# A change to a kernel

A Trainium2 kernel in raw Bass for eight cores. Each change is traced through the code before it is run; then its result is given, and at the end why.

## The inputs

From the reference program:

~~~python
kernel_name = 'mk_seq_postln_d1_jaxref_r8_28b925'
_drawn_inputs = setup_inputs
def setup_inputs(seed: int=0):
    np.random.seed(seed)
    _w = jnp.asarray
    def _L0_attn_setup():
        import math
        import jax, jax.numpy as jnp
        import numpy as np
        B, T, C, H = (8, 128, 128, 16)
        HD = C // H
        key = jax.random.key(seed)
        ks = jax.random.split(key, 7)
        return {'x': jax.random.normal(ks[0], (B, T, C), dtype=jnp.float32), 'Wattn': jax.random.normal(ks[1], (C, 3 * C), dtype=jnp.float32) * 0.02, 'battn': jax.random.normal(ks[2], (3 * C,), dtype=jnp.float32) * 0.02, 'Wproj': jax.random.normal(ks[3], (C, C), dtype=jnp.float32) * 0.02, 'bproj': jax.random.normal(ks[4], (C,), dtype=jnp.float32) * 0.02, 'embk': jax.random.normal(ks[5], (T, HD), dtype=jnp.float32) * 0.02, 'embv': jax.random.normal(ks[6], (T, HD), dtype=jnp.float32) * 0.02}
    _L0_attn_in = _L0_attn_setup()
    def _L0_ffn_setup():
        import jax, jax.numpy as jnp
        import numpy as np
        B, S, H, I, E_ROUTED, TOP_K = (8, 256, 128, 256, 8, 2)
        def _expert(x, Wg, Wu, Wd):
            return jax.nn.silu(x @ Wg.T) * (x @ Wu.T) @ Wd.T
        key = jax.random.key(seed)
        ks = jax.random.split(key, 9)
        s = 0.02
        return {'x': jax.random.normal(ks[0], (B, S, H), dtype=jnp.float32), 'Wg_s': jax.random.normal(ks[1], (I, H), dtype=jnp.float32) * s, 'Wu_s': jax.random.normal(ks[2], (I, H), dtype=jnp.float32) * s, 'Wd_s': jax.random.normal(ks[3], (H, I), dtype=jnp.float32) * s, 'Wg': jax.random.normal(ks[4], (E_ROUTED, I, H), dtype=jnp.float32) * s, 'Wu': jax.random.normal(ks[5], (E_ROUTED, I, H), dtype=jnp.float32) * s, 'Wd': jax.random.normal(ks[6], (E_ROUTED, H, I), dtype=jnp.float32) * s, 'Wr': jax.random.normal(ks[7], (E_ROUTED, H), dtype=jnp.float32) * s, 'rb': jnp.zeros((E_ROUTED,), dtype=jnp.float32)}
    _L0_ffn_in = _L0_ffn_setup()
    _d = {'L0_attn_x': _L0_attn_in['x'], 'L0_attn_Wattn': _L0_attn_in['Wattn'], 'L0_attn_battn': _L0_attn_in['battn'], 'L0_attn_Wproj': _L0_attn_in['Wproj'], 'L0_attn_bproj': _L0_attn_in['bproj'], 'L0_attn_embk': _L0_attn_in['embk'], 'L0_attn_embv': _L0_attn_in['embv'], 'L0_ffn_Wg_s': _L0_ffn_in['Wg_s'], 'L0_ffn_Wu_s': _L0_ffn_in['Wu_s'], 'L0_ffn_Wd_s': _L0_ffn_in['Wd_s'], 'L0_ffn_Wg': _L0_ffn_in['Wg'], 'L0_ffn_Wu': _L0_ffn_in['Wu'], 'L0_ffn_Wd': _L0_ffn_in['Wd'], 'L0_ffn_Wr': _L0_ffn_in['Wr'], 'L0_ffn_rb': _L0_ffn_in['rb']}
    _x0 = _d['L0_attn_x']
    _d['L0_attn_x'] = jax.random.normal(jax.random.fold_in(jax.random.key(seed), 1), (16, 256, 128), dtype=_x0.dtype)
    del _x0
    return _d
def setup_inputs(seed=0):
    import zlib
    import numpy as np
    out = dict(_drawn_inputs(seed))
    spreads = {'L0_ffn_rb': (0.0, 0.8)}
    factors = {'L0_attn_Wattn': 7.242,
     'L0_attn_battn': 8.0,
     'L0_attn_Wproj': 6.179,
     'L0_attn_bproj': 2.747,
     'L0_attn_embk': 8.0,
     'L0_attn_embv': 8.0,
     'L0_ffn_Wg_s': 6.703,
     'L0_ffn_Wu_s': 6.509,
     'L0_ffn_Wd_s': 6.449,
     'L0_ffn_Wg': 8.0,
     'L0_ffn_Wu': 8.0,
     'L0_ffn_Wd': 8.0,
     'L0_ffn_Wr': 8.0}
    for name, (base, spread) in spreads.items():
        noise = np.random.default_rng([zlib.crc32(name.encode()), seed]).standard_normal(out[name].shape)
        drawn = base * np.exp(spread * noise) if base else spread * noise
        out[name] = jnp.asarray(drawn.astype(out[name].dtype))
    for name, factor in factors.items():
        out[name] = (out[name] * factor).astype(out[name].dtype)
    return out
~~~

## The kernel

This version passes the check below. Parts that the changes do not touch are left out, as marked.

~~~python
from contextlib import ExitStack
import concourse.bass as bass
from concourse import mybir
ALU = mybir.AluOpType
ACT = mybir.ActivationFunctionType
AX = mybir.AxisListType
F32 = mybir.dt.float32
F16 = mybir.dt.float16
BF16 = mybir.dt.bfloat16
I32 = mybir.dt.int32
CORES = 8
P = 128
EPS = 1e-5
H = 16
class LayerNorm:
    STEPS = 10
    ROOT_BITS = float(0x5f3759df - (1 << 22))
    def __init__(self, sb, name, rows):
        self.rows = rows
        self.stats = sb(name + "_stats", [P, rows, 6], F32)
        self.mean_var = sb(name + "_mean_var", [P, rows, 2], F32)
        work = sb(name + "_work", [P, 4, rows], F32)
        self.half, self.root, self.prod, self.square = (work[:, i, :] for i in range(4))
    def before(self, step):
        made = [self.rows, self.rows, 1, 1, 1, 1, 1, 2, 2, 1]
        return sum(made[:step])
    def count(self):
        return self.before(self.STEPS)
# ... lines 29 to 52 left out
        for to in (w.root, w.prod):
# ... lines 54 to 61 left out
def layer_norm_apply(nc, dve, root_ready, value, dst, src, w, done):
    dve.wait_ge(root_ready, value)
    for i in range(w.rows):
        nc.vector.tensor_scalar(dst[:, i, :], src[:, i, :], w.mean_var[:, i, 0:1], w.root[:, i:i + 1], ALU.subtract,
                                ALU.mult).then_inc(done, 1)
def attention_and_experts(nc, x, first, Wkv, xT1, bv, Wp, bp, ekrows, evrows, Wup, Wdn, WrT, rb,
                          ident_in, masks_in, quad_mask_in, pair_mask_in, seld_in, causal_in, tri_in, out):
    B, T, C = x.shape
    D = C // H
    REL = T - P
    G = T // 8
    PAIRS = G // 2
    SCALE = 1.0 / float(D) ** 0.5
    QUADS = H // 4
    E1, I = Wup.shape[1], Wup.shape[3]
    E = E1 - 1
    TILES = B * T // P
    CH = T // P
    TOK = T
    UNITS = 2 * E1
    SUMS = E1 * CH
    RANK = 5
    THIRDS = 3
    THIRD = E1 // THIRDS
    LAG, KEPT = 4, 10
    HELD = 5
    FLUSH = 1
    assert B == 2 and C == P and T == 2 * P and D == 8 and I == 2 * P
    ctx = ExitStack()
    with ctx:
        def sem(name):
            return ctx.enter_context(nc.semaphore(name))
        def sb(name, shape, dt):
            return ctx.enter_context(nc.sbuf_tensor(name, shape, dt))
# ... lines 96 to 139 left out
        causal_sel = sb("causal_sel", [P, P + 32], BF16)
        warm = sb("warm", [P, P], BF16)
        ESW = T + 8
        ek32 = sb("ek32", [P, ESW], F32)
        ekh = sb("ekh", [P, ESW], F16)
        ekl = sb("ekl", [P, ESW], F16)
        evw = sb("evw", [P, 2, 16, 8, D], F32)
        xTb = [first_in[:, 0:T], sb("xTb1", [P, T], F32)]
        xb = [sb(f"xb{m}", [P, 2, C], F32) for m in range(B)]
        qs = [sb(f"qs{m}", [P, 2, T], F16) for m in range(B)]
        qbd = sb("qbd", [P, 2, G, P], F16)
        quads = sb("quads", [P, QUADS * (G * 32 + 2 * T)], F16)
        q_quad = quads[:, 0:QUADS * G * 32].rearrange("p (q g c) -> p q g c", q=QUADS, g=G)
        q_spread, k_spread = (quads[:, at:at + QUADS * T].rearrange("p (q t) -> p q t", q=QUADS)
                              for at in (QUADS * G * 32, QUADS * (G * 32 + T)))
        GOWN = [G // 2, G]
        q_by_place = [sb(f"q_by_place{m}", [P, 2, 8, GOWN[m], 2], F16) for m in range(B)]
        q_own = [sb(f"q_own{m}", [P, H, GOWN[m], 2], F16) for m in range(B)]
        q2 = [sb(f"q2_{m}", [P, G, P], F16) for m in range(B)]
        ks = [sb(f"ks{m}", [P, 2, T], F16) for m in range(B)]
        v1 = [sb(f"v1_{m}", [P, 2, H, 32], F32) for m in range(B)]
        nmax = sb("nmax", [P, G], F32)
        WB = [P * (g // (G // 2) + 1) for g in range(G)]
        PB = [sum(WB[:g]) for g in range(G)]
        prob = sb("prob", [P, sum(WB)], F32)
        pt = sb("pt", [P, (G + G // 2) * P], F32)
        pt0, pt1 = pt[:, 0:G * P], pt[:, G * P:(G + G // 2) * P]
        z1 = sb("z1", [P, H // 4, T], F32)
        z2 = sb("z2", [P, H, 2 * 4, 8], F32)
        S = [ctx.enter_context(nc.psum_tensor(f"S{i}", [P, 512], F32)) for i in range(4)]
        TB = [ctx.enter_context(nc.psum_tensor(f"TB{i}", [P, 512], F32)) for i in range(3)]
        XB = ctx.enter_context(nc.psum_tensor("XB", [P, 512], F32))
        by_unit = qbd[:, :, :, :].rearrange("p a g c -> p (a g c)").bitcast(F32)
        acc = [by_unit[:, TOK * c:TOK * (c + 1)].rearrange("p (i c) -> p i c", i=CH) for c in range(0, 2)]
        res = [by_unit[:, TOK * c:TOK * (c + 1)].rearrange("p (i c) -> p i c", i=CH) for c in range(2, 4)]
        sg = [by_unit[:, TOK * i:TOK * (i + 1)] for i in range(4, 4 + HELD)]
        hid = [by_unit[:, TOK * i:TOK * (i + 1)] for i in range(4 + HELD, 4 + 2 * HELD)]
        hidh, hidl = ([quads[:, TOK * i:TOK * (i + 1)] for i in range(at, at + KEPT)] for at in (0, KEPT))
        SEL = TB + [XB]
        GU, DB = TB + S[0:2], S[2:4]
        rows = XB[:, 0:2 * C].rearrange("p (i c) -> p i c", i=2)
        LG = XB[:, T:T + TILES * E]
        qd = [nc.dram_tensor(f"qd{m}", [H, 2, D, 8, 2 * GOWN[m]], F16, kind="Internal").ap() for m in range(B)]
        qk_by_channel = [nc.dram_tensor(f"{name}_by_channel", [2, P, T], F16, kind="Internal").ap() for name in "qk"]
        y1d = [nc.dram_tensor(f"y1d{n}", [H // 4, P, T], F32, kind="Internal").ap() for n in range(B)]
        rdend = [nc.dram_tensor(f"rdend{n}", [H, T], F32, kind="Internal").ap() for n in range(B)]
        Z2_ROW = H * 2 * 4 * 8
        Y2_BLOCK = 32 * Z2_ROW + 4 * 8
        y2d = [nc.dram_tensor(f"y2d{n}", [4, Y2_BLOCK], F32, kind="Internal").ap() for n in range(B)]
        def by_channel(n):
            src = y1d[n][0, 0, 0:1]
            return bass.AP(tensor=src.tensor, offset=src.offset, ap=[[T, D], [32 * T, H], [1, T]])
        def own_windows(n, a, half):
            src = y2d[n][2 * a, 4 * 8 * half:4 * 8 * half + 1]
            return bass.AP(tensor=src.tensor, offset=src.offset, ap=[[2 * 4 * 8, D * H], [D * Z2_ROW + 8, 8], [1, 8]])
        def by_window(y):
            return y[:, :].rearrange("p (w a j) -> p a w j", a=2, j=8)
        def turned_windows(y):
            return y[:, :].rearrange("p (a w j) -> p a w j", a=2, j=8)
# ... lines 199 to 226 left out
        qhi_done = sem("qhi_done")
        qlo_done = sem("qlo_done")
        khi_done = sem("khi_done")
        klo_done = sem("klo_done")
        v_ready = sem("v_ready")
        v_done = sem("v_done")
        qbdh_v = sem("qbdh_by_vector")
        qbdl_v = sem("qbdl_by_vector")
        quad_v = sem("quads_by_vector")
        q_quad_spill = sem("q_quad_spill")
# ... lines 237 to 243 left out
        sel_ready = sem("sel_ready")
        sel_done = sem("sel_done")
        q2_done = sem("q2_done")
        score_ready = sem("score_ready")
        max_done = sem("max_done")
# ... lines 249 to 293 left out
        ORDER = [15, 14, 13, 12, 11, 10, 1, 0, 9, 8, 3, 2, 7, 6, 5, 4]
        assert sorted(ORDER) == list(range(PAIRS))
        def bank(o, n):
            return S[(o + 2 * n) % 4]
        GROUPS = [(28, 1), (28, 0), (24, 1), (24, 0), (20, 1), (20, 0), (0, 0), (16, 1), (16, 0), (4, 0), (12, 0),
                  (8, 0)]
        SLOT = [[4, 5, 6, 7, 8, 9, 10, 11, 12, 13, None, None], [3, 4, 5, 6, 8, 9, 10, 11, 12, 13, None, None]]
        NG = len(GROUPS)
        PT1_LAST = 7
        BY_DVE = [[2, 4, 7, 9], [1, 3, 4, 5, 7, 9, 10]]
        BY_ACT = [[i for i in range(NG) if i not in by_dve] for by_dve in BY_DVE]
        Y_ORDER = list(range(4))
        Y_ACT = Y_ORDER[0::2]
        Y_DVE = Y_ORDER[1::2]
        GP = G // 4
        PIECES = [3, 2, 0, 1]
        PIECE_AT = [0, 4, 6, 12]
        def count(g, gs):
            return sum(1 for j in gs if j <= g)
        def y_bank(i, n):
            if i < 2:
                return bank(i, n)
            return bank(2 + i % 2, n) if n else TB[i % 2]
        def y_ready_wait(eng, n, i):
            eng.wait_ge(y_ready, n * len(Y_ORDER) + Y_ORDER.index(i) + 1)
        def y_out_wait(eng, n, i):
            if i in Y_ACT:
                eng.wait_ge(y_out_a, n * len(Y_ACT) + Y_ACT.index(i) + 1)
            else:
                eng.wait_ge(y_out_v, n * len(Y_DVE) + Y_DVE.index(i) + 1)
        def group_out_wait(eng, n, g):
            done, by = (tr_out_a, BY_ACT) if g in BY_ACT[n] else (tr_out_v, BY_DVE)
            eng.wait_ge(done, sum(map(len, by[:n])) + count(g, by[n]))
        def spare_unit(n):
            return {B * E1 - 3: B * UNITS - HELD, B * E1 - 2: B * UNITS - HELD + 1}.get(n)
        def down_bank(n):
            spare = spare_unit(n)
            return DB[n % 2] if spare is None else GU[spare % HELD]
        def by_head(part, g0, groups):
            return (qbd[:, part, g0:g0 + groups, :].rearrange("p g (h t) -> p g h t", h=H),
                    qs[0][:, part, 8 * g0:8 * (g0 + groups)].rearrange("p (g t) -> p g t", t=8).unsqueeze(2)
                    .broadcast_to([P, groups, H, 8]),
                    masks[:, 0, :].rearrange("p (h t) -> p h t", h=H).unsqueeze(1).broadcast_to([P, groups, H, 8]))
        def by_place(m, a):
            to = q_by_place[m][:, a, :, :, :]
            words = 2 * GOWN[m]
            return bass.AP(tensor=to.tensor, offset=to.offset, ap=[to.ap[0], [2 * words, 4], [words + 1, 2], [2, GOWN[m]]])
        def by_token(m, p):
            to = q2[m][:, :, :].rearrange("p g c -> p (g c)").bitcast(I32).rearrange("p (g h k) -> p g h k", g=G, h=H)
            own = q_own[m][:, :, :, :].rearrange("p h g s -> p (h g s)").bitcast(I32).rearrange("p (h g) -> p g h", h=H)
            at = slice(p * GP, (p + 1) * GP)
            return (to[:, at, :, :], own[:, at, :].unsqueeze(3).broadcast_to([P, GP, H, 4]),
                    pair_mask[:, :].unsqueeze(1).unsqueeze(1).broadcast_to([P, GP, H, 4]))
        def by_quad_head(quad):
            return (q_quad[:, quad, :, :].rearrange("p g (h t) -> p g h t", t=8),
                    q_spread[:, quad, :].rearrange("p (g t) -> p g t", t=8).unsqueeze(2).broadcast_to([P, G, 4, 8]),
                    quad_mask[:, :].rearrange("p (h t) -> p h t", t=8).unsqueeze(1).broadcast_to([P, G, 4, 8]))
        def normalise(ops, eng, n):
            eng.wait_ge(y1_back[n], 32)
            eng.wait_ge(y2_back[n], 4 * 16)
            ops.tensor_tensor(turned_windows(yT2[n]), by_window(yT1[n]), turned_windows(yT2[n]),
                              ALU.add).then_inc(ysum_done[n], 1)
            eng.wait_ge(ysum_done[n], 1)
            ops.tensor_tensor(by_window(yT1[n]), turned_windows(yT2[n]), by_window(rden[n]),
                              ALU.mult).then_inc(yT_done[n], 1)
# ... lines 359 to 361 left out
            def spill_q(m):
                for a in range(2):
                    sp.wait_ge(q_placed[m], a + 1)
                    sp.dma_start(qd[m][:, a].rearrange("h d r w -> h d (r w)"),
                                 q_by_place[m][:, a, :, :, :].rearrange("p r g s -> p (r g s)")).then_inc(q_spill[m], 16)
            def fetch_own_q(m):
                sp.wait_ge(q_spill[m], 32)
                sp.dma_start(q_own[m][:, :, :, :].rearrange("p h g s -> p h (g s)"),
                             qd[m].rearrange("h a d r w -> (a d r) h w")).then_inc(q_own_in[m], 16)
            def spill_quads(i, part_done, src, spilled):
                sp.wait_ge(*part_done)
                sp.dma_start(qk_by_channel[i].rearrange("a c t -> c a t"), src[:, :, :]).then_inc(spilled, 16)
            def spread_quads(i, parts, dst, spilled, landed):
                sp.wait_ge(spilled, 16)
                for part, a in enumerate(parts):
                    sp.dma_start(dst[32 * part:32 * part + 32, :, :],
                                 qk_by_channel[i][a].rearrange("(q c) t -> c q t", q=QUADS)).then_inc(landed, 16)
            def spill_y1(n):
                y_out_wait(sp, n, 0)
                y_out_wait(sp, n, 1)
                sp.dma_start(y1d[n].rearrange("j p t -> p j t"), z1[:, :, :]).then_inc(y1_spill[n], 16)
            def back_y1(n):
                sp.wait_ge(y1_spill[n], 16)
                sp.dma_start(yT1[n][:, :], by_channel(n)).then_inc(y1_back[n], 16)
            def spill_rden(n):
                sp.wait_ge(sums_out, n + 1)
                sp.dma_start(rdend[n].rearrange("h (g t) -> g h t", t=8),
                             sums_turned[n][:, :].rearrange("g (h t) -> g h t", t=8)).then_inc(rden_spill[n], 16)
            def spread_rden(n):
                sp.wait_ge(rden_spill[n], 16)
                sp.dma_start(rden[n][:, :], rdend[n].unsqueeze(0).broadcast_to([D, H, T])).then_inc(y1_back[n], 16)
            def spill_y2(n):
                y_out_wait(sp, n, 2)
                y_out_wait(sp, n, 3)
                for quad in range(4):
                    at = slice(32 * quad, 32 * quad + 32)
                    sp.dma_start(y2d[n][quad, 0:32 * Z2_ROW].rearrange("(p f) -> p f", p=32),
                                 z2[at, :, :, :].rearrange("p h w j -> p (h w j)")).then_inc(y2_spill[n][quad // 2], 16)
            def back_y2(n):
                for a in range(2):
                    sp.wait_ge(y2_spill[n][a], 32)
                    for half in range(2):
                        at = P * a + T // 4 * half
                        sp.dma_start(yT2[n][:, at:at + T // 4].rearrange("p (w j) -> p w j", j=8),
                                     own_windows(n, a, half)).then_inc(y2_back[n], 16)
            def load_xb(n):
                sp.dma_start(xb[n][:, :, :], x[n].rearrange("(i p) c -> p i c", p=P)).then_inc(xb_in[n], 16)
# ... lines 409 to 453 left out
        def _(pool):
# ... lines 455 to 462 left out
            def residual(n):
                pool.wait_ge(xb_in[n], 16)
                nc.gpsimd.tensor_tensor(xpb[n][:, :, :], xb[n][:, :, :],
                                        bp_bc[:, :].unsqueeze(1).broadcast_to([P, 2, C]), ALU.add).then_inc(xpb_done, 1)
            def third_of(w, i):
                mine = w[:, THIRD * i:THIRD * i + THIRD]
                return mine.rearrange("p e c -> p (e c)") if len(w.shape) == 3 else mine.rearrange("p e a c -> p (e a c)")
            def weights(i, gates_and_ups, downs):
                if i < 2 * THIRDS:
                    return third_of(gates_and_ups[:, i % 2, :, :], i // 2)
                return third_of(downs, i - 2 * THIRDS)
            def load_weights(i):
                if i:
                    pool.wait_ge(w32_in[i - 1], 16)
                if i >= 2 * THIRDS:
                    pool.wait_ge(w_lo_done, i - 2 * THIRDS + 1)
                at = THIRD * (i // 2 if i < 2 * THIRDS else i - 2 * THIRDS)
                mine = Wup[i % 2, at:at + THIRD, :, :] if i < 2 * THIRDS else Wdn[at:at + THIRD, :, :]
                pool.dma_start(w32[:, i % (2 * THIRDS), :].rearrange("p (e c) -> p e c", e=THIRD),
                               mine.rearrange("e p c -> p e c")).then_inc(w32_in[i], 16)
            def split_weights(i):
                hi, lo = weights(i, wuph, wdnh), weights(i, wupl, wdnl)
                whole = w32[:, i % (2 * THIRDS), :]
                pool.wait_ge(w32_in[i], 16)
                nc.gpsimd.tensor_copy(hi, whole).then_inc(w_hi_done, 1)
                pool.wait_ge(w_hi_done, i + 1)
                nc.gpsimd.tensor_tensor(lo, whole, hi, ALU.subtract).then_inc(w_lo_done, 1)
            pool.wait_ge(xT_in[1], 16)
            for i in range(2 * THIRDS):
                load_weights(i)
            pool.wait_ge(bp_in, 16)
            residual(0)
            pool.wait_ge(q2_done, 2 + len(PIECES))
            for i in range(2 * THIRDS):
                split_weights(i)
                if i in (THIRDS - 1, 2 * THIRDS - 2):
                    load_weights(2 * THIRDS + (i > THIRDS))
                if i == 2 * THIRDS - 2:
                    pool.wait_ge(router_in, 3 * 16)
                    nc.gpsimd.tensor_copy(wrh[:, :], wr32[:, :]).then_inc(wr_done, 1)
                    residual(1)
                    pool.wait_ge(wr_done, 1)
                    nc.gpsimd.tensor_tensor(wrl[:, :], wr32[:, :], wrh[:, :], ALU.subtract).then_inc(wr_done, 1)
            load_weights(3 * THIRDS - 1)
            pool.wait_ge(x1_done, 2)
            split_weights(2 * THIRDS)
            split_weights(2 * THIRDS + 1)
            def low(n):
                pool.wait_ge(hi_done, n + 1)
                nc.gpsimd.tensor_tensor(hidl[n % KEPT][:, :], hid[n % HELD][:, :], hidh[n % KEPT][:, :],
                                        ALU.subtract).then_inc(lo_done, 1)
            for n in range(B * UNITS):
# ... lines 515 to 517 left out
                if n == 2 * PROJECT_AT - 4:
                    normalise(nc.gpsimd, pool, 1)
        @block.tensor
        def _(pe):
            def keep_warm(times):
                for _ in range(times):
                    nc.tensor.matmul(TB[2][:, 0:P], warm[:, :], warm[:, :], start=True, stop=True)
            def project_q(m, bank_):
                pe.wait_ge(xT_in[m], 16)
                nc.tensor.matmul(bank_, wq, xTb[m][:, :], start=True, stop=True).then_inc(q_ready, 1)
            def project_k(m, bank_):
                pe.wait_ge(wk_scaled, 1)
                nc.tensor.matmul(bank_, wk, xTb[m][:, :], start=True, stop=True).then_inc(k_ready, 1)
            def project_v(m, bank_):
                for i in range(2):
                    last = nc.tensor.matmul(bank_[:, C * i:C * i + C], xTb[m][:, P * i:P * i + P], wv, start=True,
                                            stop=True)
                last.then_inc(v_ready, 1)
            def select(s):
                g = G - 4 * (s + 1)
                if s == 3:
                    pe.wait_ge(qlo_done, 2)
                    pe.wait_ge(klo_done, 2)
                for a in range(2):
                    pe.wait_ge((qbdh_v, qbdl_v)[a], min(s, 2) + 1)
                    last = nc.tensor.matmul(SEL[s][64 * a:64 * a + 64, :], seld[:, :],
                                            qbd[:, a, g:g + 4, :].rearrange("p g c -> p (g c)"),
                                            start=True, stop=True, tile_position=(0, 64 * a))
                last.then_inc(sel_ready, 1)
            def by_head_wait(n, o):
                if n == 0 and o in PIECE_AT[2:]:
                    pe.wait_ge(qbdh_v, PIECE_AT.index(o) + 2)
                    pe.wait_ge(qbdl_v, PIECE_AT.index(o) + 2)
                elif n and o == 0:
                    pe.wait_ge(quad_v, QUADS)
                    pe.wait_ge(k_spread_in, 4 * 16)
            def by_token_wait(n, o):
                if n == 0 and o == 0:
                    pe.wait_ge(ek_ready, 3)
                    pe.wait_ge(causal_ready, 16)
                if n == 0 and o in (0, 2, 4, 8):
                    pe.wait_ge(sel_done, (0, 2, 4, 8).index(o) + 1)
                if o in PIECE_AT:
                    i = PIECE_AT.index(o)
                    if n or i >= 2:
                        pe.wait_ge(q2_done, 2 + i + 1 if n else i - 1)
            def scores(n, o):
                j = ORDER[o]
                by_head_wait(n, o)
                if o >= 4:
                    pe.wait_ge(exp_done, n * PAIRS + o - 3)
                elif n and o < 2:
                    pe.wait_ge(exp_done, n * PAIRS - 1 + o)
                elif n:
                    y_out_wait(pe, n - 1, o - 2)
                elif o == 2:
                    pe.wait_ge(v_done, 1)
                W2 = 16 * (j + 1)
                s0 = max(0, 16 * j - REL)
                if n == 0:
                    for a in range(2):
                        out_ = bank(o, n)[:, 256 * a:256 * a + W2]
                        qh, ql = qbd[:, 0, 2 * j + a, :], qbd[:, 1, 2 * j + a, :]
                        nc.tensor.matmul(out_, qh, ks[n][:, 0, 0:W2], start=(a == 0), stop=False, skip_group_check=True)
                        nc.tensor.matmul(out_, ql, ks[n][:, 0, 0:W2], start=False, stop=False, skip_group_check=True)
                    if o == 0:
                        pe.wait_ge(klo_done, n + 1)
                    for a in range(2):
                        nc.tensor.matmul(bank(o, n)[:, 256 * a:256 * a + W2], qbd[:, 0, 2 * j + a, :],
                                         ks[n][:, 1, 0:W2], start=False, stop=False, skip_group_check=True)
                else:
                    for a in range(2):
                        for quad in range(QUADS):
                            at = slice(32 * quad, 32 * quad + 32)
                            nc.tensor.matmul(bank(o, n)[at, 256 * a:256 * a + W2], q_quad[:, quad, 2 * j + a, :],
                                             k_spread[:, quad, 0:W2], start=(a == 0), stop=False,
                                             skip_group_check=True, tile_position=(0, 32 * quad))
                by_token_wait(n, o)
                for a in range(2):
                    g = 2 * j + a
                    out_ = bank(o, n)[:, 256 * a:256 * a + W2]
                    qr = q2[n][:, g, :]
                    off = T - 8 - 8 * g
                    nc.tensor.matmul(out_[:, s0:W2], qr, ekh[:, off + s0:off + W2], start=False, stop=False,
                                     skip_group_check=True)
                    nc.tensor.matmul(out_[:, s0:W2], qr, ekl[:, off + s0:off + W2], start=False, stop=False,
                                     skip_group_check=True)
                nc.tensor.matmul(bank(o, n)[:, :].rearrange("p (a w) -> p a w", a=2)[:, :, W2 - 16:W2],
                                 causal_sel[:, 0:P], causal_sel[:, P:P + 32].rearrange("p (a s) -> p a s", a=2),
                                 start=False, stop=True, skip_group_check=True).then_inc(score_ready, 1)
            def turn(n, i):
                g0, blk = GROUPS[i]
                done = 1 + max(ORDER.index(g0 // 2), ORDER.index(g0 // 2 + 1))
                pe.wait_ge(exp_done, n * PAIRS + done)
                if i >= 3:
                    group_out_wait(pe, n, i - 3)
                elif n and i < 2:
                    y_out_wait(pe, n - 1, 2 + i)
                elif n:
                    pe.wait_ge(sums_out, n)
                for j in range(4):
                    at = PB[g0 + j] + P * blk
                    last = nc.tensor.transpose(TB[i % 3][:, P * j:P * j + P], prob[:, at:at + P], ident[:, :])
                last.then_inc(tr_ready, 1)
            def content(n, i, blk):
                if blk == 1:
                    group_out_wait(pe, n, PT1_LAST)
                    pe.wait_ge(exp_done, n * PAIRS + 13 + i)
                else:
                    group_out_wait(pe, n, BY_ACT[n][-1])
                    group_out_wait(pe, n, BY_DVE[n][-1])
                src = (pt1 if blk else pt0)[:, :].rearrange("p (g h t) -> p g h t", h=H, t=8)
                for jj in range(2):
                    for hq in range(4):
                        h = 4 * (2 * i + jj) + hq
                        o = bank(i, n)[32 * hq:32 * hq + 32, T * jj + P * blk:T * jj + T]
                        last = nc.tensor.matmul(o, v1[n][:, blk, h, :], src[:, :, h, :],
                                                start=(jj == 0 and blk == 1), stop=(blk == 0),
                                                skip_group_check=True, tile_position=(0, 32 * hq))
                if blk == 0:
                    last.then_inc(y_ready, 1)
# ... lines 639 to 657 left out
            def turn_sums(n):
                pe.wait_ge(rden_done, n + 1)
                nc.tensor.transpose(TB[2][0:G, 0:P], sums[n][:, :], ident[:, :]).then_inc(sums_ready, 1)
            def project_out(n):
                if n == 0:
                    pe.wait_ge(v_done, 2)
                else:
                    pe.wait_ge(xl_done, n)
                    pe.wait_ge(logit_done, n)
                pe.wait_ge(wp_in, 16)
                pe.wait_ge(yT_done[n], 1)
                for i in range(2):
                    last = nc.tensor.matmul(XB[:, C * i:C * i + C], yT1[n][:, P * i:P * i + P], wp[:, :], start=(i == 0),
                                            stop=True, skip_group_check=True)
                last.then_inc(proj_ready, 1)
            def turn_rows(n):
                pe.wait_ge(x1_done, 2 * n + 2)
                for i in range(2):
                    last = nc.tensor.transpose(XB[:, P * i:P * i + P], acc[n][:, i, :], ident[:, :])
                last.then_inc(xturn_ready, 1)
            def router(c):
                pe.wait_ge(xl_done, c + 1)
                pe.wait_ge(wr_done, 2)
                for t in range(c * CH, c * CH + CH):
                    o = LG[:, E * t:E * t + E]
                    xh, xl = xTh[:, P * t:P * t + P], xTl[:, P * t:P * t + P]
                    nc.tensor.matmul(o, xh, wrh[:, :], start=(t == c * CH), stop=False, skip_group_check=True)
                    nc.tensor.matmul(o, xh, wrl[:, :], start=False, stop=False, skip_group_check=True)
                    end = nc.tensor.matmul(o, xl, wrh[:, :], start=False, stop=True, skip_group_check=True)
                end.then_inc(logit_ready, 1)
            pe.wait_ge(warm_ready, 1)
            keep_warm(26)
            project_q(0, XB[:, 0:T])
            keep_warm(10)
            project_k(0, S[3][:, 0:T])
            project_v(0, S[2])
            pe.wait_ge(seld_ready, 16)
            select(0)
            select(1)
            pe.wait_ge(qlo_done, 1)
            project_q(1, XB[:, 0:T])
            project_k(1, XB[:, T:2 * T])
            pe.wait_ge(khi_done, 1)
            for o in range(PAIRS):
                scores(0, o)
                if o == 2:
                    select(2)
                    select(3)
                if o == 4:
                    pe.wait_ge(sel_done, 3)
                    pe.wait_ge(ident_ready, 16)
                    pe.wait_ge(prob_zeroed, 4)
                for i in range(NG):
                    if SLOT[0][i] == o:
                        turn(0, i)
            pe.wait_ge(v_rest_ready, 2)
            content(0, 0, 1)
            turn(0, NG - 2)
            scores(1, 0)
            content(0, 1, 1)
            turn(0, NG - 1)
            scores(1, 1)
            pe.wait_ge(sel_done, 4)
            project_v(1, XB)
            content(0, 0, 0)
            content(0, 1, 0)
            turn_sums(0)
            pe.wait_ge(ev_in, 16)
            for o in range(2, PAIRS):
                if o < len(Y_ORDER):
                    relative(0, o)
                scores(1, o)
                for i in range(NG):
                    if SLOT[1][i] == o:
                        turn(1, i)
            content(1, 0, 1)
            turn(1, NG - 2)
            content(1, 1, 1)
# ... lines 736 to 743 left out
            def up(c, u):
# ... lines 745 to 750 left out
                elif n == 2:
                    pe.wait_ge(sums_out, 2)
                elif n >= len(TB):
                    y_out_wait(pe, 1, n - len(TB) + 2)
                xh, xl = xTh[:, c * TOK:c * TOK + TOK], xTl[:, c * TOK:c * TOK + TOK]
                if c == 0 and half == 0 and e % THIRD == 0:
                    pe.wait_ge(w_lo_done, 2 * (e // THIRD + 1))
                for w in range(2):
# ... lines 759 to 764 left out
            def down(n):
# ... lines 766 to 768 left out
                elif n >= 2:
                    pe.wait_ge(acc_done, (n - 1 if n < B * E1 - 1 else n - 3) * CH)
                else:
                    y_out_wait(pe, 1, n)
                e = n % E1
                pe.wait_ge(w_lo_done, 2 * THIRDS + e // THIRD + 1)
                for half in range(2):
                    pe.wait_ge(hi_done, 2 * n + half + 1)
                    pe.wait_ge(lo_done, 2 * n + half + 1)
                    for i in range(CH):
                        hh, hl = (t[(2 * n + half) % KEPT][:, P * i:P * i + P] for t in (hidh, hidl))
                        o = down_bank(n)[:, P * i:P * i + P]
                        nc.tensor.matmul(o, hh, wdnh[:, e, half, :], start=(half == 0 and i == 0), stop=False,
                                         skip_group_check=True)
                        nc.tensor.matmul(o, hh, wdnl[:, e, half, :], start=False, stop=False, skip_group_check=True)
# ... lines 784 to 786 left out
            for c in range(B):
                for e in range(E1):
                    n = c * E1 + e
                    up(c, 2 * e)
                    if n >= LAG and not c * E1 <= n < c * (E1 + FLUSH):
                        down(n - LAG)
                    up(c, 2 * e + 1)
# ... lines 794 to 802 left out
        def _(act):
            def bias_q(m):
                act.wait_ge(q_ready, m + 1)
                if m:
                    act.wait_ge(k_ready, m + 1)
                nc.scalar.activation(qs[m][:, 0, :], XB[:, 0:T], ACT.Identity, bias=bqk_col[:, 0:1]).then_inc(qhi_done, 1)
            def bias_k(m, kb):
                act.wait_ge(k_ready, m + 1)
                nc.scalar.activation(ks[m][:, 0, :], kb, ACT.Identity, bias=bks_col[:, 0:1]).then_inc(khi_done, 1)
            def place_q(m):
                act.wait_ge(places_zeroed, m + 1)
                act.wait_ge(qlo_done, m + 1)
                for a in range(2):
                    nc.scalar.activation(by_place(m, a), qs[m][:, a, 0:8 * GOWN[m]]
                                         .rearrange("p (g q s) -> p q s g", q=4, s=2), ACT.Copy).then_inc(q_placed[m], 1)
            def exps(n, o):
                j = ORDER[o]
                act.wait_ge(max_done, n * PAIRS + o + 1)
                if n and o in (0, 12):
                    act.wait_ge(tr_ready, n * NG - (2 if o == 0 else 0))
                W2 = 16 * (j + 1)
                for a in range(2):
                    g = 2 * j + a
                    last = nc.scalar.activation(prob[:, PB[g]:PB[g] + W2], bank(o, n)[:, 256 * a:256 * a + W2],
                                                ACT.Exp, bias=nmax[:, g:g + 1], accum_out=sums[n][:, g:g + 1])
                last.then_inc(exp_done, 1)
            def turned(n, i):
                g0, blk = GROUPS[i]
                act.wait_ge(tr_ready, n * NG + i + 1)
                dst = pt1[:, P * (g0 - G // 2):P * (g0 - G // 2) + 512] if blk else pt0[:, P * g0:P * g0 + 512]
                nc.scalar.activation(dst, TB[i % 3][:, :], ACT.Copy).then_inc(tr_out_a, 1)
            def take_y(n, i):
                y_ready_wait(act, n, i)
# ... lines 836 to 847 left out
            def take_sums(n):
                act.wait_ge(sums_ready, n + 1)
                nc.scalar.activation(sums_turned[n][:, :], TB[2][0:G, 0:P], ACT.Copy).then_inc(sums_out, 1)
            def rows_hi(n):
                act.wait_ge(xturn_ready, n + 1)
                nc.scalar.activation(xTh[:, n * T:n * T + T], XB[:, 0:T], ACT.Copy).then_inc(xh_done, 1)
            def gates(c):
                act.wait_ge(logit_done, c + 1)
                nc.scalar.activation(half_turn[:, c * CH:c * CH + CH, :], logit[:, c * CH:c * CH + CH, :], ACT.Tanh,
                                     scale=0.5).then_inc(half_turned, 1)
                act.wait_ge(half_turned, c + 1)
                nc.scalar.activation(gate[:, c * CH:c * CH + CH, :], half_turn[:, c * CH:c * CH + CH, :], ACT.Copy,
                                     scale=0.5, bias=0.5).then_inc(gate_done, 1)
# ... lines 861 to 894 left out
            def silu(n):
                act.wait_ge(up_ready, n + 1)
                if n >= HELD:
                    act.wait_ge(hid_done, n - HELD + 1)
                nc.scalar.activation(sg[n % HELD][:, :], GU[n % HELD][:, 0:TOK], ACT.Silu).then_inc(silu_done, 1)
            def hidden_hi(n):
                act.wait_ge(hid_done, n + 1)
                if n >= KEPT:
                    act.wait_ge(down_ready, (n - KEPT) // 2 + 1)
                nc.scalar.activation(hidh[n % KEPT][:, :], hid[n % HELD][:, :], ACT.Copy).then_inc(hi_done, 1)
# ... lines 905 to 919 left out
        def _(dve):
            def split_lo(to, hi, bank_, bias, done):
                nc.vector.scalar_tensor_tensor(out=to, in0=bank_, scalar=bias, in1=hi, op0=ALU.add,
                                               op1=ALU.subtract).then_inc(done, 1)
            def split_q_lo(m):
                dve.wait_ge(qhi_done, m + 1)
                if m:
                    dve.wait_ge(khi_done, m + 1)
                split_lo(qs[m][:, 1, :], qs[m][:, 0, :], XB[:, 0:T], bqk_col[:, 0:1], qlo_done)
            def split_k_lo(m, kb):
                dve.wait_ge(khi_done, m + 1)
                split_lo(ks[m][:, 1, :], ks[m][:, 0, :], kb, bks_col[:, 0:1], klo_done)
            def take_v(m, vb):
                dve.wait_ge(v_ready, m + 1)
                nc.vector.tensor_tensor(v1[m][:, :, :, 0:D],
                                        vb[:, 0:2 * C].rearrange("p (b h d) -> p b h d", b=2, h=H),
                                        bv_bc[:, :].rearrange("p (h d) -> p h d", h=H).unsqueeze(1)
                                        .broadcast_to([P, 2, H, D]), ALU.add).then_inc(v_done, 1)
            def q_by_head(g0, groups):
                nc.vector.tensor_tensor(*by_head(0, g0, groups), ALU.mult).then_inc(qbdh_v, 1)
                if g0 == G - 4:
                    dve.wait_ge(qlo_done, 1)
                nc.vector.tensor_tensor(*by_head(1, g0, groups), ALU.mult).then_inc(qbdl_v, 1)
            def quads(first_quad):
                dve.wait_ge(q_spread_in, 4 * 16)
                dve.wait_ge(quad_mask_ready, 16)
                for quad in range(first_quad, first_quad + 2):
                    nc.vector.tensor_tensor(*by_quad_head(quad), ALU.mult).then_inc(quad_v, 1)
            def q_by_token(m, p):
                dve.wait_ge(q_own_in[m], 16)
                dve.wait_ge(pair_mask_ready, 16)
                nc.vector.tensor_tensor(*by_token(m, p), ALU.bitwise_and).then_inc(q2_done, 1)
            def take_selected(s):
                g = G - 4 * (s + 1)
                dve.wait_ge(sel_ready, s + 1)
                nc.vector.tensor_tensor(q2[0][:, g:g + 4, :], SEL[s][:, :].rearrange("p (g c) -> p g c", g=4),
                                        masks[:, 1, :].unsqueeze(1).broadcast_to([P, 4, P]), ALU.mult).then_inc(sel_done, 1)
            def maxima(n, o):
                j = ORDER[o]
                W2 = 16 * (j + 1)
                dve.wait_ge(score_ready, n * PAIRS + o + 1)
                nc.vector.tensor_reduce(nmax[:, 2 * j:2 * j + 2],
                                        bank(o, n)[:, :].rearrange("p (a w) -> p a w", a=2)[:, :, 0:W2],
                                        AX.X, ALU.max, negate=True).then_inc(max_done, 1)
            def turned(n, i):
                g0, blk = GROUPS[i]
                dve.wait_ge(tr_ready, n * NG + i + 1)
                dst = pt1[:, P * (g0 - G // 2):P * (g0 - G // 2) + 512] if blk else pt0[:, P * g0:P * g0 + 512]
                nc.vector.tensor_copy(dst, TB[i % 3][:, :]).then_inc(tr_out_v, 1)
            def take_y(n, i):
                y_ready_wait(dve, n, i)
                if i == 1:
                    if n:
                        dve.wait_ge(y1_spill[n - 1], 16)
                    nc.vector.tensor_copy(z1[:, 2:4, :], bank(1, n)[:, :].rearrange("p (j t) -> p j t", j=2)).then_inc(y_out_v, 1)
                else:
                    if n:
                        for half in range(2):
# ... lines 978 to 981 left out
            def invert(n):
                dve.wait_ge(exp_done, (n + 1) * PAIRS)
                nc.vector.reciprocal(sums[n][:, :], sums[n][:, :]).then_inc(rden_done, 1)
            def first_norm_step(n, step):
                if step == 0:
                    dve.wait_ge(proj_ready, n + 1)
                    dve.wait_ge(xpb_done, n + 1)
                    nc.vector.tensor_tensor(xpb[n][:, :, :], rows, xpb[n][:, :, :], ALU.add).then_inc(residual_done, 1)
                elif step <= LayerNorm.STEPS:
                    layer_norm_step(nc, dve, ln_chain, n * ln[0].count(), xpb[n], lambda i: (residual_done, n + 1), ln[n],
                                    step - 1)
                else:
                    layer_norm_apply(nc, dve, ln_chain, (n + 1) * ln[0].count(), acc[n], xpb[n], ln[n], x1_done)
            def rows_lo(n):
                dve.wait_ge(xh_done, n + 1)
                nc.vector.tensor_tensor(xTl[:, n * T:n * T + T], XB[:, 0:T], xTh[:, n * T:n * T + T],
                                        ALU.subtract).then_inc(xl_done, 1)
            def add_bias(c):
                dve.wait_ge(logit_ready, c + 1)
                nc.vector.tensor_tensor(logit[:, c * CH:c * CH + CH, :],
                                        LG[:, E * CH * c:E * CH * (c + 1)].rearrange("p (t e) -> p t e", e=E),
                                        rb_bc[:, :].unsqueeze(1).broadcast_to([P, CH, E]), ALU.add).then_inc(logit_done, 1)
# ... lines 1004 to 1017 left out
            split_k_lo(0, S[3][:, 0:T])
            take_selected(0)
            dve.wait_ge(ek_in, 16)
            nc.vector.tensor_scalar(ekh[:, :], ek32[:, :], ek32[:, 0:1], None, ALU.subtract).then_inc(ek_ready, 1)
            dve.wait_ge(ek_ready, 2)
            nc.vector.scalar_tensor_tensor(out=ekl[0:64, :], in0=ek32[0:64, :], scalar=ek32[0:64, 0:1], in1=ekh[0:64, :],
                                           op0=ALU.subtract, op1=ALU.subtract).then_inc(ek_ready, 1)
            take_selected(1)
            dve.wait_ge(bv_in, 16)
            take_v(0, S[2])
            for o in range(PAIRS):
                maxima(0, o)
                if o == 0:
                    split_q_lo(1)
                    split_k_lo(1, XB[:, T:2 * T])
                if o in (0, 3, 8):
                    q_by_head(GP * PIECES[1 + (0, 3, 8).index(o)], GP)
                if o == 2:
                    take_selected(2)
                if o == 5:
                    take_selected(3)
                if o in (4, 9):
                    q_by_token(0, PIECES[2 if o == 4 else 3])
                if o in (11, 13):
                    quads(0 if o == 11 else 2)
                if o == 15:
                    q_by_token(1, PIECES[0])
                for i in BY_DVE[0]:
                    if SLOT[0][i] == o:
                        turned(0, i)
            invert(0)
            maxima(1, 0)
            q_by_token(1, PIECES[1])
            maxima(1, 1)
            take_v(1, XB)
            q_by_token(1, PIECES[2])
            q_by_token(1, PIECES[3])
            take_y(0, 1)
            for o in range(2, PAIRS):
# ... lines 1057 to 1073 left out
            def hidden(n):
                dve.wait_ge(silu_done, n + 1)
                if n >= HELD:
                    dve.wait_ge(lo_done, n - HELD + 1)
                nc.vector.tensor_tensor(hid[n % HELD][:, :], sg[n % HELD][:, :], GU[n % HELD][:, TOK:2 * TOK],
                                        ALU.mult).then_inc(hid_done, 1)
# ... lines 1080 to 1113 left out
            def finish_step(c, step):
                if step < LayerNorm.STEPS:
                    layer_norm_step(nc, dve, ln2_chain, c * ln2[0].count(), acc[c],
                                    lambda i: (acc_done, (c + 1) * SUMS - CH + i + 1), ln2[c], step)
                else:
                    layer_norm_apply(nc, dve, ln2_chain, (c + 1) * ln2[0].count(), res[c], acc[c], ln2[c], fin_done)
# ... lines 1120 to 1154 left out
PROJECT_AT, TURN_AT = 5, 8
def build_program(inputs):
    nc = bass.Bass("TRN2", target_bir_lowering=False)
    args = {name: nc.dram_tensor(f"in_{name}", shape, mybir.dt.from_np(dtype), kind="ExternalInput").ap()
            for name, (shape, dtype) in inputs.items()}
    out = nc.dram_tensor("out_0", inputs["x"][0], F32, kind="ExternalOutput").ap()
    attention_and_experts(nc, *args.values(), out)
    return nc
def kernel(L0_attn_x, L0_attn_Wattn, L0_attn_battn, L0_attn_Wproj, L0_attn_bproj, L0_attn_embk,
# ... lines 1164 to 1170 left out
    B, T, C = x.shape
    mine = B // CORES
    E = L0_ffn_Wr.shape[0]
# ... lines 1174 to 1177 left out
    ekrows = np.tile(f(L0_attn_embk)[dist, p[:64, None] // 8], (2, 1))
# ... lines 1179 to 1198 left out
    def each_row(v):
        return np.broadcast_to(f(v).reshape(1, -1), (128, v.shape[0]))
# ... lines 1201 to 1218 left out
~~~

## The check

Each version is built for the chip and then run in the instruction-level simulator with its race detector on. The run must end, and the outputs must be finite and agree with the reference within bounds. A version can fail by a data race, a semaphore race, a deadlock, NaN or inf, wrong values, a read of memory that it has not written, or a refusal by the build. The simulator fills memory that was never written with NaN and refuses most reads of bytes that still belong to an earlier tile.

## Change 1, to the kernel above

~~~diff
--- before.py
+++ after.py
@@ -152,7 +152,7 @@
         q_quad = quads[:, 0:QUADS * G * 32].rearrange("p (q g c) -> p q g c", q=QUADS, g=G)
         q_spread, k_spread = (quads[:, at:at + QUADS * T].rearrange("p (q t) -> p q t", q=QUADS)
                               for at in (QUADS * G * 32, QUADS * (G * 32 + T)))
-        GOWN = [G // 2, G]
+        GOWN = [3 * G // 4, G]
         q_by_place = [sb(f"q_by_place{m}", [P, 2, 8, GOWN[m], 2], F16) for m in range(B)]
         q_own = [sb(f"q_own{m}", [P, H, GOWN[m], 2], F16) for m in range(B)]
         q2 = [sb(f"q2_{m}", [P, G, P], F16) for m in range(B)]
@@ -175,7 +175,7 @@
         sg = [by_unit[:, TOK * i:TOK * (i + 1)] for i in range(4, 4 + HELD)]
         hid = [by_unit[:, TOK * i:TOK * (i + 1)] for i in range(4 + HELD, 4 + 2 * HELD)]
         hidh, hidl = ([quads[:, TOK * i:TOK * (i + 1)] for i in range(at, at + KEPT)] for at in (0, KEPT))
-        SEL = TB + [XB]
+        SEL = TB[0:2]
         GU, DB = TB + S[0:2], S[2:4]
         rows = XB[:, 0:2 * C].rearrange("p (i c) -> p i c", i=2)
         LG = XB[:, T:T + TILES * E]
@@ -492,7 +492,7 @@
                 load_weights(i)
             pool.wait_ge(bp_in, 16)
             residual(0)
-            pool.wait_ge(q2_done, 2 + len(PIECES))
+            pool.wait_ge(q2_done, 2 * len(PIECES) - 1)
             for i in range(2 * THIRDS):
                 split_weights(i)
                 if i in (THIRDS - 1, 2 * THIRDS - 2):
@@ -535,17 +535,14 @@
                 last.then_inc(v_ready, 1)
             def select(s):
                 g = G - 4 * (s + 1)
-                if s == 3:
-                    pe.wait_ge(qlo_done, 2)
-                    pe.wait_ge(klo_done, 2)
                 for a in range(2):
-                    pe.wait_ge((qbdh_v, qbdl_v)[a], min(s, 2) + 1)
+                    pe.wait_ge((qbdh_v, qbdl_v)[a], s + 1)
                     last = nc.tensor.matmul(SEL[s][64 * a:64 * a + 64, :], seld[:, :],
                                             qbd[:, a, g:g + 4, :].rearrange("p g c -> p (g c)"),
                                             start=True, stop=True, tile_position=(0, 64 * a))
                 last.then_inc(sel_ready, 1)
             def by_head_wait(n, o):
-                if n == 0 and o in PIECE_AT[2:]:
+                if n == 0 and o in PIECE_AT[1:]:
                     pe.wait_ge(qbdh_v, PIECE_AT.index(o) + 2)
                     pe.wait_ge(qbdl_v, PIECE_AT.index(o) + 2)
                 elif n and o == 0:
@@ -555,12 +552,12 @@
                 if n == 0 and o == 0:
                     pe.wait_ge(ek_ready, 3)
                     pe.wait_ge(causal_ready, 16)
-                if n == 0 and o in (0, 2, 4, 8):
-                    pe.wait_ge(sel_done, (0, 2, 4, 8).index(o) + 1)
+                if n == 0 and o in (0, 2):
+                    pe.wait_ge(sel_done, o // 2 + 1)
                 if o in PIECE_AT:
                     i = PIECE_AT.index(o)
-                    if n or i >= 2:
-                        pe.wait_ge(q2_done, 2 + i + 1 if n else i - 1)
+                    if n or i:
+                        pe.wait_ge(q2_done, len(PIECES) - 1 + i + 1 if n else i)
             def scores(n, o):
                 j = ORDER[o]
                 by_head_wait(n, o)
@@ -700,11 +697,8 @@
             pe.wait_ge(khi_done, 1)
             for o in range(PAIRS):
                 scores(0, o)
-                if o == 2:
-                    select(2)
-                    select(3)
                 if o == 4:
-                    pe.wait_ge(sel_done, 3)
+                    pe.wait_ge(sel_done, 2)
                     pe.wait_ge(ident_ready, 16)
                     pe.wait_ge(prob_zeroed, 4)
                 for i in range(NG):
@@ -717,7 +711,8 @@
             content(0, 1, 1)
             turn(0, NG - 1)
             scores(1, 1)
-            pe.wait_ge(sel_done, 4)
+            pe.wait_ge(qlo_done, 2)
+            pe.wait_ge(klo_done, 2)
             project_v(1, XB)
             content(0, 0, 0)
             content(0, 1, 0)
@@ -1032,12 +1027,8 @@
                     split_k_lo(1, XB[:, T:2 * T])
                 if o in (0, 3, 8):
                     q_by_head(GP * PIECES[1 + (0, 3, 8).index(o)], GP)
-                if o == 2:
-                    take_selected(2)
-                if o == 5:
-                    take_selected(3)
-                if o in (4, 9):
-                    q_by_token(0, PIECES[2 if o == 4 else 3])
+                if o in (2, 4, 9):
+                    q_by_token(0, PIECES[1 + (2, 4, 9).index(o)])
                 if o in (11, 13):
                     quads(0 if o == 11 else 2)
                 if o == 15:
~~~

### Trace

1. The hunks in order.
 - `GOWN` goes from [16, 32] to [24, 32]. It sizes `q_by_place[0]`, `q_own[0]`, `qd[0]`, `by_place`, `by_token` and the slice in `place_q`.
 - `SEL` becomes `TB[0:2]`, so TB[2] and XB leave selection.
 - Pool's `q2_done` wait goes from 6 to 7.
 - `select` loses its `qlo_done`/`klo_done` 2 waits, and its `qbdh_v`/`qbdl_v` threshold is `s + 1`.
 - `by_head_wait` now also waits at o=4.
 - `by_token_wait` has new `sel_done` and `q2_done` thresholds.
 - In the PE loop, select(2) and select(3) go, and the o==4 `sel_done` wait falls from 3 to 2.
 - Before `project_v(1, XB)`, `sel_done` 4 becomes `qlo_done` 2 and `klo_done` 2.
 - On DVE, take_selected(2) and (3) go, and `q_by_token(0, ·)` runs at o = 2, 4, 9.

2. Is every group of `q2[0]` still written? With G=32, GP=8 and PIECES=[3,2,0,1], select(0) has g=28 and select(1) has g=24, giving groups 24..31. `q_by_token(0, PIECES[1..3])` takes pieces 2, 0, 1: groups 16..23, 0..7, 8..15. That makes 32 in all. The highest `own` slice is 16:24 of 24, within bounds; the old size of 16 would not have held it.

3. Geometry at 24. `by_place` has `words` = 48 and pattern [96,4],[49,2],[2,24]. The last element is 3·96+49+46 = 383, and one `a` block holds 8·24·2 = 384. The source `qs[0][:, a, 0:192]` splits as g=24, q=4, s=2. Token 8g+2q+s lands at row r=2q+s, group g, slot s, as the pair masking needs. The spill moves 128 rows of 384 into `qd[0][:, a]`, [16,8,384]. The fetch reads (a d r) with strides 3072, 384, 48, which is 128 rows at step 48, with h at step 6144 and w of 48, into `[P,16,48]`. `own` as int32 is [p, (h g)] with 16·24 words; `by_token` reads [P,8,16,4] against an equal shape. All three operands are in SBUF, start at partition 0 and are viewed as I32 for bitwise_and. The shapes agree.

4. Are the off-slot halves of `q_by_place[0]` zeroed over the larger tensor? `place_q` waits `places_zeroed` m+1, but the zeroing lines are left out. The tensor's shape comes from `GOWN[m]`; whether the zeroing names the whole tensor is not visible, and no printed line shows a fixed 16.

5. Space: `q_by_place[0]` grows 2·8·8·2·2 = 512 bytes and `q_own[0]` grows 16·8·2·2 = 512 bytes, 1 KiB together. Several tensor declarations are left out, so no total can be formed; growth is small.

6. `q2_done` counts. DVE: piece 2 → 1 (after maxima(0,2)), piece 0 → 2 (after maxima(0,4)), piece 1 → 3 (after maxima(0,9)), then m=1 pieces 3, 2, 0, 1 → 4, 5, 6, 7. PE for n=0: o=4 waits 1, o=6 waits 2, o=12 waits 3. ORDER[4:6] = 11, 10 uses groups 20..23; ORDER[6:8] = 1, 0 uses 0..3; ORDER[8:10] = 9, 8 uses 16..19, covered by count 1; ORDER[10:12] = 3, 2 uses 4..7; ORDER[12:] = 7..4 uses 8..15. For n=1 the waits are 3+i+1 = 4, 5, 6, 7 at o = 0, 4, 6, 12. Pool's 7 is the new total. These thresholds match their producers exactly.

7. `qbd` counts. Two four-group builds must precede the loop, in partly omitted lines; the retained select waits of 1 and 2 match them. In the loop, o=0 gives 3 (piece 2), o=3 gives 4 (piece 0), o=8 gives 5 (piece 1). Did removing select(2) drop the guard for piece 2 at o=4? It held a `qbdh_v`/`qbdl_v` 3 wait. `o in PIECE_AT[1:]` now gives 1+2 = 3 on both semaphores at o=4; o=6 gives 4 and o=12 gives 5. The new slice supplies the lost guard.

8. Selection banks. select(0) writes TB[0], select(1) writes TB[1]; DVE reads each and raises `sel_done` to 1 and 2. PE waits 1 at o=0 (groups 28..31 for o=0,1) and 2 at o=2 (24..27 for o=2,3). turn(0,0) at SLOT 4 overwrites TB[0] after `sel_done` 2. turn(0,2) writes TB[2], whose only earlier printed users are PE's own `keep_warm` matmuls, with no reader; PE matmuls complete in program order per the Trainium skill's TensorE page. Nothing remains to collide there.

9. XB. project_q(1) and project_k(1) fill both halves. ACT reads them in bias_q(1) and bias_k(1), then DVE reads them in split_q_lo(1) and split_k_lo(1). The removed select(3) was the next XB writer and carried the two waits. Now the next is `project_v(1, XB)`, directly behind `pe.wait_ge(qlo_done, 2)` and `pe.wait_ge(klo_done, 2)`. Each DVE split waits on `khi_done` 2; with ACT a strict FIFO, and bias_q(1) presumably before bias_k(1) as the q split's `khi_done` wait implies, both ACT reads are covered. In the same-bank terms of the Trainium skill's PSUM page, no reader remains when PE writes.

10. Other orders that select(3) carried: scores(1,·) reads `q_quad` and `k_spread` under `quad_v` 4 and `k_spread_in` 64, not `ks[1]`. S[3] from project_k(0) is covered by `klo_done` 1 at o=0, and S[2] by `v_done` 1 at o=2.

11. Can the earlier DVE wait deadlock? `q_by_token(0,2)` at o=2 waits `q_own_in[0]` 16 before maxima(0,3). That needs place_q(0) on ACT, then spill and fetch on SP. place_q(0) needs only `places_zeroed` 1 and `qlo_done` 1, both reachable. A cycle appears only if ACT issues place_q(0) after exps(0,3), or SP puts a late wait ahead of the fetch. The ACT and SP main sequences are left out. The old first use was at o=4, so an early placement is plausible, and no printed line makes a cycle.

12. PE against DVE: scores(0,4) needs `q2_done` 1, produced after maxima(0,2), which needs only scores(0,2). scores(0,6) needs count 2 after maxima(0,4); scores(0,12) needs 3 after maxima(0,9). Every producer lies behind an earlier score. Pool's 7 comes after take_v(1), which needs project_v(1), whose waits are DVE's o=0 work. This graph is acyclic.

13. Weighing: no certain fault is found. The riskiest new access is PE overwriting XB in project_v(1) with the selection chain gone, closed by the two moved waits; next is piece 2 of `qbd` at o=4, closed by `PIECE_AT[1:]`. The residual risks are the unseen place of place_q(0) (deadlock) and the unseen zeroing. The forecast is a pass.

Verdict before the run: it passes the check (chance of passing: 85 in 100).

### Result

The version passed the check. It also gave the right result on a Trainium2 chip.

## Why change 1 passed

A near version read memory that it had not written, or went out of bounds:

~~~text
RuntimeError: Attempt to read data for sbuf tensor qbd (id: 75) accessed memory that's uninitialized
~~~

From that version to this one:

~~~diff
--- before.py
+++ after.py
@@ -543,5 +543,5 @@
                 last.then_inc(sel_ready, 1)
             def by_head_wait(n, o):
-                if n == 0 and o in PIECE_AT[2:]:
+                if n == 0 and o in PIECE_AT[1:]:
                     pe.wait_ge(qbdh_v, PIECE_AT.index(o) + 2)
                     pe.wait_ge(qbdl_v, PIECE_AT.index(o) + 2)
~~~

The easiest break was the by-head guard for groups 16..23 in both parts of `qbd` (`qbd[:, 0]` and `qbd[:, 1]`). `q_by_head(GP * PIECES[1], GP)` builds them on DVE after `maxima(0, 0)`, raising `qbdh_v` and `qbdl_v` to 3. In the passing kernel, PE ran `select(2)` after `scores(0, 2)`, and its `min(s, 2) + 1` waited for 3 on both. `scores(0, 4)`, with `ORDER[4]` = 11 and groups 22 and 23, came later on PE and inherited that wait.

The change removes `select(2)`. The line `if n == 0 and o in PIECE_AT[1:]` now waits for 1 + 2 = 3 at o=4, before the first matmul.

The near version kept `PIECE_AT[2:]`. Its new `q2_done` 1 wait sits in `by_token_wait`, after the matmuls that read `qbd`. `exp_done` 1 needs only `maxima(0, 0)`, while DVE still has both splits and the build to do. The message names `qbd` as uninitialized. It does not name the instruction, but the code leaves only the by-head matmuls of `scores(0, 4)` unguarded: `scores(0, 5)` comes behind the `q2_done` 1 wait, which DVE raises after the build, and o=6 waits for 4.

The rule comes from the code: a removed consumer takes its waits with it, and the first remaining access that relied on them needs them, unless another wait already covers it.

`project_v(1, XB)` likewise received `qlo_done` 2 and `klo_done` 2 directly. Omitting those was not run here.

The trace in hindsight. Step 7 decided it: it found that `select(2)` had carried the count of 3 and that `PIECE_AT[1:]` restores it at o=4. Step 9 did the same for XB.

Step 11 is false in "A cycle appears only if ACT issues place_q(0) after exps(0,3), or SP puts a late wait": a late producer of `places_zeroed`, or of the `pair_mask_ready` 16 that `q_by_token` also waits for, could close one too.

Steps 4 and 11 rested on left-out lines, as did step 5's space total and step 9's ACT order. Step 9 did not need that order: `split_q_lo(1)` itself waits for `qhi_done` 2, which covers the read of `bias_q(1)`. The simulator pass settles these doubts for the simulator: zeroing, fit and reachable waits. The separate chip run gave the right result.

To carry over. When a PE block such as `select(2)` is removed, list each semaphore count it waited for and check that the next access to the same bytes or PSUM bank that relied on it, a read or a write, waits for that count, or is covered by another wait, before its first matmul that reads or writes there, not after it.
